# A change to a kernel

A Trainium2 kernel in raw Bass. Each change is traced through the code before it is run; then its result is given, and at the end why.

## The inputs

From the reference program:

~~~python
kernel_name = 'mk_prb_d2_jaxref_r4_d24a75'
~~~

The reference program's inputs, by name, type and shape:

~~~text
L0_attn_x: float32 [2, 2048, 256]
L0_attn_Wq: float32 [256, 256]
L0_attn_bq: float32 [256]
L0_attn_Wk: float32 [256, 256]
L0_attn_bk: float32 [256]
L0_attn_Wv: float32 [256, 256]
L0_attn_bv: float32 [256]
L0_attn_gamma: float32 [256]
L0_attn_beta: float32 [256]
L0_ffn_Wr: float32 [256, 8]
L0_ffn_br: float32 [8]
L0_ffn_W1: float32 [8, 256, 256]
L0_ffn_b1: float32 [8, 256]
L0_ffn_W2: float32 [8, 256, 256]
L0_ffn_b2: float32 [8, 256]
L1_attn_w_qkv: float32 [256, 768]
L1_attn_w_proj: float32 [256, 256]
L1_ffn_router_weight: float32 [16, 256]
L1_ffn_e_bias: float32 [16]
L1_ffn_gate_w: float32 [16, 128, 256]
L1_ffn_up_w: float32 [16, 128, 256]
L1_ffn_down_w: float32 [16, 256, 128]
L1_ffn_sh_gate_w: float32 [256, 256]
L1_ffn_sh_up_w: float32 [256, 256]
L1_ffn_sh_down_w: float32 [256, 256]
~~~

## The kernel

This version passes the check below. Parts that the changes do not touch are left out, as marked.

~~~python
from contextlib import ExitStack
import concourse.bass as bass
from concourse import mybir
P = 128
ALU = mybir.AluOpType
ACT = mybir.ActivationFunctionType
AX = mybir.AxisListType
F32 = mybir.dt.float32
BF16 = mybir.dt.bfloat16
I32 = mybir.dt.int32
U32 = mybir.dt.uint32
class Steps:
# ... lines 13 to 26 left out
        self.last = [0] * lanes
# ... lines 28 to 31 left out
        self.last[lane] = self.n
# ... lines 33 to 42 left out
def wait(eng, sem, value):
    if not (isinstance(value, int) and value <= 0):
        eng.wait_ge(sem, value)
# ... lines 46 to 539 left out
def attention(nc, qs_dram, ks_dram, vs_dram, kbias_dram, mask_dram, att_dram, slots_dram, x_dram, xn_dram, ffn_dram, gamma, x1_dram,
# ... lines 541 to 570 left out
    last = [max(g for g in range(NG) if groups[g][0] == qb) for qb in range(NB)]
# ... lines 572 to 633 left out
    cut = sb("c_cut", [P, W1])
# ... lines 635 to 670 left out
    rows_in = sem("c_rows_in")
# ... lines 672 to 687 left out
    with nc.Block() as block:
        @block.sync
        def _(sp):
# ... lines 691 to 705 left out
            def rows(m, qb):
# ... lines 707 to 710 left out
                for hh in range(HQ):
                    sp.dma_start(qa[rest_at[hh]:rest_at[hh] + 3, m % 2, hh, qb * QB:(qb + 1) * QB].rearrange("c (t n) -> c t n", n=P),
                                 mT[12 * hh:12 * hh + 12, :]).then_inc(rows_in, 16)
# ... lines 714 to 796 left out
        def _(pe):
# ... lines 798 to 811 left out
            for kind, n, a, hh in steps:
# ... lines 813 to 829 left out
                elif kind == "score":
# ... lines 831 to 833 left out
                    if hh == 0 and (a == 0 or groups[a - 1][0] != qb):
                        pe.wait_ge(rows_in, (n * NB + qb + 1) * 64)
# ... lines 836 to 877 left out
        def _(dve):
# ... lines 879 to 949 left out
            for j, (kind, n, a, hh) in enumerate(steps):
# ... lines 951 to 986 left out
                elif kind == "rows":
                    dve.wait_ge(mturn_ok, n * NB + a + 1)
                    wait(dve, rows_in, (n * NB + a) * 64)
# ... lines 990 to 1310 left out
    consts, counted, taken = sem("r_consts"), sem("r_counted"), sem("r_taken")
# ... lines 1312 to 1633 left out
            def take_values(n, bm, r):
                wait(dve, u_ok, n + 1)
                wait(dve, w_ok, n)
                nc.vector.tensor_copy(ttb[:], pu[:]).then_inc(uc_ok, 1)
            def divide(n, bm, r):
                s = r % 2
                if n == 0:
                    dve.wait_ge(c_ok, 1)
                wait(dve, ex_ok, n * 2 + 2)
                nc.vector.tensor_tensor(rs[:, s:s + 1], sums[:, r, 0:1], sums[:, r, 1:2], ALU.add).then_inc(rs_ok, 1)
                wait(dve, rs_ok, n * 2 + 1)
                nc.vector.reciprocal(rs[:, s:s + 1], rs[:, s:s + 1]).then_inc(rs_ok, 1)
                wait(dve, rs_ok, n * 2 + 2)
                wait(dve, w_ok, n + 1)
                nc.vector.tensor_scalar(tsc[:], pw[:, 0:32], rs[:, s:s + 1], None, ALU.mult).then_inc(ts_ok, 1)
                wait(dve, ts_ok, n + 1)
                dst = tbd[:, bass.ds(n, 1), :][:, 0]
                nc.vector.tensor_tensor(dst.rearrange("p (h d) -> p h d", h=2), tsc[:].rearrange("p (h d) -> p h d", h=2),
                                        over(bmask[:], 16), ALU.mult).then_inc(o_ok, 1)
            staggered(dve, NPR, DEPTH, [(2, take_counts), (2, normalise_marks), (1, maximum), (1, shift_marks), (4, divide), (3, take_values), (2, route)], 4)
def scatter(nc, dst, index, src):
    return nc.gpsimd.indirect_dma_start(out=dst, out_offset=bass.IndirectOffsetOnAxis(ap=index.bitcast(U32), axis=0), in_=src,
                                        in_offset=None)
def inverse(nc, KTb, Vb, VTb, tbd, W, comb, rank, ends, ahead, place, share, owner, rows_dram, xrows, slots_dram, early, TOPK, NPR, ITERS,
            ctx):
    sb = lambda name, shape, dt=F32: ctx.enter_context(nc.sbuf_tensor(name, shape, dt))
    ps = lambda name, shape, dt=F32: ctx.enter_context(nc.psum_tensor(name, shape, dt))
    sem = lambda name: nc.alloc_semaphore(name=name)
    NG, M = NPR // 4, VTb.shape[2]
    two = [slice(h * M, (h + 1) * M) for h in range(2)]
    At, X = (sb(f"i_{n}", [P, NPR, M]) for n in ("At", "X"))
    B3 = sb("i_B3", [P, NPR, M])
    eye = sb("i_eye", [P, M])
    eyes = sb("i_eyes", [P, 3, M])
    NR, E = comb.shape[1], comb.shape[2]
    NT = owner.shape[1]
    C = xrows.shape[2] - 16
    chain = sem("r_chain2")
    tiles_i = sb("r_tiles_i", [1, NT], I32)
    tiles_f = sb("r_tiles_f", [1, NT])
    by = sb("r_by2", [P, NR, E])
    placef = sb("r_placef2", [P, NR])
    before = sb("r_before", [1, NT, E])
    ownerf = sb("r_ownerf", [1, NT])
    consts, share_ok, tag_ok, sent = (sem(f"r_{n}") for n in ("consts2", "share_ok", "tag_ok", "sent"))
    chain_p = sem("r_chain_p")
    pm = ps("i_pm", [P, 2 * NG, 4 * P])
    pq = pm[:, :, 0:4 * M].rearrange("p b (k m) -> p b k m", m=M)
    id0, eye_ok, mm_ok, dv_ok, ac_ok, w_ok = (
        sem(f"i_{n}") for n in ("id0", "eye_ok", "mm_ok", "dv_ok", "ac_ok", "w_ok"))
    rows_in = [sem(f"r_rows_in{i}") for i in range(2)]
    with nc.Block() as block:
        @block.sync
        def _(sp):
            for i, part in enumerate((slice(0, NR // 4), slice(NR // 4, NR))):
                sp.dma_start(xrows[:, part, 0:C], rows_dram.rearrange("(n p) c -> p n c", p=P)[:, part]).then_inc(rows_in[i], 16)
        @block.gpsimd
        def _(pool):
            nc.gpsimd.memset(eye[:], 0.0).then_inc(id0, 1)
            for h in range(2):
                pool.wait_ge(id0, h + 1)
                nc.gpsimd.affine_select(out=eye[:], in_=eye[:], compare_op=ALU.not_equal, fill=1.0, base=-h * M,
                                        pattern=[[-1, M]], channel_multiplier=1).then_inc(id0, 1)
            pool.wait_ge(id0, 3)
            for i, v in enumerate((7.0, 15.0, 13.0)):
                nc.gpsimd.tensor_scalar(eyes[:, i, :], eye[:], v, None, ALU.mult).then_inc(eye_ok, 1)
            step = Steps(pool, chain_p)
            step(nc.gpsimd.iota(tiles_i[:], pattern=[[1, NT]], base=0, channel_multiplier=0))
            nc.gpsimd.tensor_copy(tiles_f[:], tiles_i[:]).then_inc(consts, 1)
            nc.gpsimd.memset(xrows[:, :, C:], 0.0).then_inc(tag_ok, 1)
            pool.wait_ge(tag_ok, 1)
            for k in range(-(-early // NR)):
                if k:
                    pool.wait_ge(sent, 16 * k * NR)
                nc.gpsimd.iota(xrows[:].bitcast(I32)[:, :, C:C + 1], pattern=[[P * TOPK, NR], [1, 1]], base=k,
                               channel_multiplier=TOPK).then_inc(tag_ok, 1)
                wait(pool, share_ok, k)
                nc.gpsimd.tensor_copy(xrows[:, :, C + 1:C + 2], share[:, k].unsqueeze(2)).then_inc(tag_ok, 1)
                pool.wait_ge(tag_ok, 2 * k + 3)
                for t in range(min(NR, early - k * NR)):
                    if k == 0 and t in (0, NR // 4):
                        pool.wait_ge(rows_in[t // (NR // 4)], 16)
                    scatter(nc, slots_dram, place[:, k, t:t + 1], xrows[:, t, :]).then_inc(sent, 16)
            pool.wait_ge(sent, 16 * early)
        @block.tensor
        def _(pe):
            def iteration(it):
                plan = ((KTb, Vb), (Vb, KTb), (At, X), (At, X), (VTb, B3), (B3, VTb))
                for i, (lhs, rhs) in enumerate(plan):
                    for g in range(NG):
                        dv = {0: 0, 1: 0, 2: 1, 3: 2, 4: 3, 5: 3}[i]
                        ac = {0: 0, 1: 0, 2: 1, 3: 1, 4: 1, 5: 1}[i]
                        if dv == 0:
                            wait(pe, dv_ok, it * (3 * NG))
                            wait(pe, ac_ok, it * (3 * NG))
                        else:
                            pe.wait_ge(dv_ok, it * (3 * NG) + ((dv - 1) * NG + g + 1))
                            pe.wait_ge(ac_ok, it * (3 * NG) + ((ac - 1) * NG + g + 1))
                        if i == 5:
                            pe.wait_ge(dv_ok, it * (3 * NG) + (2 * NG + g + 1))
                        for k in range(4):
                            n = g * 4 + k
                            for h in two:
                                mm = nc.tensor.matmul(pq[h, (i % 2) * NG + g, k, :], lhs[h, n, :], rhs[h, n, :],
                                                      start=True, stop=True, tile_position=(h.start, h.start))
                        mm.then_inc(mm_ok, 1)
            for it in range(ITERS):
                iteration(it)
            pe.wait_ge(ac_ok, ITERS * 3 * NG)
            pe.wait_ge(dv_ok, ITERS * 3 * NG)
            for n in range(NPR):
                for h in two:
                    mm = nc.tensor.matmul(pm[h, 0, n * 32:(n + 1) * 32], VTb[h, n, :], tbd[h, n, :], start=True, stop=True,
                                          tile_position=(h.start, h.start))
            mm.then_inc(w_ok, 1)
        @block.scalar
        def _(act):
            for it in range(ITERS):
                for i, dst, scale in ((1, At, 1.0), (4, Vb, 0.25), (5, VTb, 0.25)):
                    for g in range(NG):
                        act.wait_ge(mm_ok, it * (6 * NG) + (i * NG + g + 1))
                        nc.scalar.activation(dst[:, g * 4:g * 4 + 4, :], pq[:, (i % 2) * NG + g], ACT.Copy,
                                             scale=scale).then_inc(ac_ok, 1)
            act.wait_ge(w_ok, 1)
            nc.scalar.copy(W[:].rearrange("p n e -> p (n e)"), pm[:, 0]).then_inc(ac_ok, 1)
            act.wait_ge(ac_ok, ITERS * 3 * NG + 1)
        @block.vector
        def _(dve):
            dve.wait_ge(eye_ok, 3)
            lanes = Lanes(dve, chain, 2)
            tt, ts = nc.vector.tensor_tensor, nc.vector.tensor_scalar
            def both(operation, *operands):
                lanes.join(1)
                lanes(0, operation, *operands)
                lanes.last[1] = lanes.last[0]
            def of_choice(dst, val, k):
                both(nc.vector.scalar_tensor_tensor, by[:], rank[:, 0], float(k), val, ALU.is_equal, ALU.mult)
                both(nc.vector.tensor_reduce, dst, by[:], AX.X, ALU.add)
            def find_place_and_share(k):
                of_choice(placef[:], ahead[:].rearrange("p e t -> p t e"), k)
                both(nc.vector.tensor_copy, place[:, k], placef[:])
                of_choice(share[:, k], comb[:], k)
                lanes.join(0)
                dve.sem_inc(share_ok, 1)
            def compare_owners():
                dve.wait_ge(consts, 1)
                both(tt, before[:], ends[0:1, :].unsqueeze(1).to_broadcast([1, NT, E]), over(tiles_f[:], E), ALU.is_le)
            def find_owners():
                both(nc.vector.tensor_reduce, ownerf[:], before[:], AX.X, ALU.add)
                both(ts, ownerf[:], ownerf[:], float(E - 1), None, ALU.min)
                both(nc.vector.tensor_copy, owner[:], ownerf[:])
                lanes.join(0)
            def polynomial(it, i, dst, e):
                for g in range(NG):
                    dve.wait_ge(mm_ok, it * (6 * NG) + (i * NG + g + 1))
                    nc.vector.scalar_tensor_tensor(dst[:, g * 4:g * 4 + 4, :], pq[:, (i % 2) * NG + g], -1.0,
                                                   eyes[:, e:e + 1, :].to_broadcast([P, 4, M]), ALU.mult,
                                                   ALU.add).then_inc(dv_ok, 1)
            for it in range(ITERS):
                for i, dst, e in ((0, X, 0), (2, X, 1), (3, B3, 2)):
                    polynomial(it, i, dst, e)
                if it + 1 < TOPK:
                    find_place_and_share(it + 1)
                elif it + 1 == TOPK:
                    compare_owners()
                elif it == TOPK:
                    find_owners()
def kernel1(nc, QT, KS, W, wproj, x1_dram, load_ahead, place, share, xrows, slots_dram, early, B, T, C, M, D, ctx):
# ... lines 1802 to 1826 left out
    tag_ok, sent = sem("k_tag_ok"), sem("k_sent")
# ... lines 1828 to 1832 left out
    with nc.Block() as block:
# ... lines 1834 to 1842 left out
        def _(pool):
# ... lines 1844 to 1850 left out
            per = -(-(TOPK * NR - early) // N)
            def send(n, u, s):
                for i in range(early + n * per, min(early + n * per + per, TOPK * NR)):
                    k, t = i // NR, i % NR
                    if t == 0:
                        wait(pool, sent, 16 * (i - early))
# ... lines 1857 to 1859 left out
                        pool.wait_ge(tag_ok, 2 * (k - early // NR + (early % NR == 0)))
                    scatter(nc, slots_dram, place[:, k, t:t + 1], xrows[:, t, :]).then_inc(sent, 16)
# ... lines 1862 to 1866 left out
            wait(pool, sent, 16 * (TOPK * NR - early))
# ... lines 1868 to 1981 left out
    py = ps[:, 4:8].rearrange("p (s b) (t c) -> p s (b t) c", s=2, c=C)
# ... lines 1983 to 2152 left out
                    nc.vector.tensor_copy(hT[:, m % 2], phT[:, m % 2]).then_inc(ht_ok, 1)
                m = n - 3
                if 0 <= m < NU:
                    dve.wait_ge(yp_ok, m + 1)
                    if m >= YB:
                        dve.wait_ge(back[m % YB], 32 * (m // YB))
                    dve.wait_ge(kept, m + 1)
                    tt(yr[:, m % YB], pyr[:, m % 2], tags[:, 2 * m:2 * m + 2, 1:2].to_broadcast([P, 2, C]), ALU.mult).then_inc(yr_ok, 1)
            step = Steps(dve, summed)
            def gate(q):
                dve.wait_ge(s_ok, q + 1)
                dve.wait_ge(u_ok, q + 1)
                if q >= 2:
                    dve.wait_ge(y_ok, 2 * (q - 1))
                tt(sh[:, q % 2], pg[:, q % 2, 1, :], ssg[:, q % 2], ALU.mult).then_inc(h_ok, 1)
            def add_routed(c, ranks):
                s = c % 2
                if ranks[0] == 0:
                    dve.wait_ge(y4_in[s], 16 * (c // 2 + 1))
                for k in ranks:
                    step(tt(result(c), result(c), by_half(y4[:, s, :, k * C:(k + 1) * C]), ALU.add))
            def add_shared(c):
                for h in range(2):
                    dve.wait_ge(y_ok, 2 * (NSH * (c + 1) - 1) + h + 1)
                    tt(result(c, h), result(c, h), by_half(py[:, c % 2, h * TH:(h + 1) * TH]), ALU.add).then_inc(o_ok, 1)
            for q in range(NQ + 1):
                if q < NQ:
                    gate(q)
                if q >= 1:
                    c, e = divmod(q - 1, NSH)
                    if e == 0:
                        add_routed(c, (0, 1))
                    else:
                        add_routed(c, (2, 3))
                        add_shared(c)
def two_layers(nc, x, Wq, bq, Wk, bk, Wv, bv, gamma, beta, Wr, br, W1, b1, W2, b2, w_qkv, w_proj, router_wT, e_bias,
               gate_w, up_w, down_w, sh_gate_w, sh_up_w, sh_down_w, out):
    B, T, C = x.shape
    N = B * T
    HEADS, HV = 16, 32
    DA = C // HEADS
    NQ = B * HEADS // 4
    NPR = B * HEADS // 2
    M, ITERS = 64, 6
    E, GROUPS, TOP_GROUPS, TOP_K, SCALE = 16, 4, 2, 4, 2.5
    I = gate_w.shape[2]
    NSH = sh_gate_w.shape[1]
    flat = lambda a: a.rearrange("b t c -> (b t) c")
    dram = lambda name, shape, dt=F32: nc.dram_tensor(name, shape, dt).ap()
    xn = dram("s_xn", [N, C])
    mask = dram("s_mask", [P, N // P])
    kbias = dram("s_kbias", [B * HEADS, T], BF16)
    qs = dram("s_qs", [2, B * C, 3, T], BF16)
    ks = dram("s_ks", [2, B * C, 3, T], BF16)
    vs = dram("s_vs", [NQ, P, T // P, 4, HV])
    ffn = dram("s_ffn", [N, C])
    att = dram("s_att", [P, NQ, T // P, 4 * DA])
    x1 = dram("s_x1", [N, C])
    XW = C + 16
    NSLOT = -(-(N * TOP_K + E * (P - 1)) // P // 8) * 8
    rows_dram = dram("s_rows", [N, C])
    turned = dram("s_turned", [N // 512, P, C // P, 512])
    slots = dram("s_slots", [NSLOT * P, XW])
    parts = dram("s_parts", [N * TOP_K + NSLOT * P, C])
    w = dict(Wq=Wq, Wk=Wk, Wv=Wv, bq=bq, bk=bk, bv=bv, Wr=Wr, br=br, W1=W1, b1=b1, W2=W2, b2=b2)
    rows = lambda a: a.rearrange("f c s t -> f (c s) t")
    with ExitStack() as kept:
        QT = kept.enter_context(nc.sbuf_tensor("QT", [P, B * C // P, T], F32))
        ahead_r, ahead = (QT[:, i * C // P:(i + 1) * C // P].rearrange("p k t -> p (k t)").rearrange("p (n t c) -> p n t c", t=4, c=C)
                          for i in range(2))
        with nc.cleanup_on_exit():
            with ExitStack() as first:
                shared, load = first_weights(nc, w, beta, C, Wr.shape[1], first)
                with ExitStack() as c:
                    norm_and_project(nc, flat(x), xn, mask, kbias, w, shared, load, QT, qs, ks, vs, ffn, B, T, C, HEADS, HV, c)
            with ExitStack() as c:
                attention(nc, rows(qs), rows(ks), vs, kbias, mask, att, slots, flat(x), xn, ffn, gamma, x1, ahead, ahead_r,
                          B, T, C, HEADS, HV, c)
        with nc.cleanup_on_exit():
            with ExitStack() as layer:
# ... lines 2233 to 2239 stand in the diff
                    W = sb("W", [P, NPR, 32])
                    xrows = sb("x_rows", [P, N // P, XW])
                    KT = xrows[:].rearrange("p n c -> p (n c)")[:, 0:B * C // P * T].rearrange("p (a t) -> p a t", t=T)
                    with ExitStack() as k23:
                        s2 = lambda name, shape: k23.enter_context(nc.sbuf_tensor(name, shape, F32))
                        comb = s2("comb", [P, N // P, E])
                        rank = s2("r_rank", [P, 2, N // P, E])
                        ends = s2("r_ends", [P, E])
                        slots_ahead = s2("r_ahead", [P, E, N // P])
                        picked = k23.enter_context(nc.sbuf_tensor("r_picked", [P, N // P, E], BF16))
                        tbd = s2("tbd", [P, NPR, 32])
                        k2T, inv, invT = (s2(n, [P, NPR, P]) for n in ("k2T", "inv", "invT"))
                        unused = [a[:].rearrange("p n c -> p (n c)")[:, NPR * M:].rearrange("p (t c) -> p t c", c=P) for a in (k2T, inv)]
                        stacked = [a[:].rearrange("p n c -> p (n c)")[:, 0:NPR * M].rearrange("p (n m) -> p n m", m=M) for a in (k2T, inv, invT)]
                        with ExitStack() as kv:
                            s3 = lambda name, shape: kv.enter_context(nc.sbuf_tensor(name, shape, F32))
                            V1 = s3("V1", [P, B, NPR // B, T // P, 32])
                            QL, KL = (s3(n, [P, B * C // P, M]) for n in ("QL", "KL"))
                            qbd = s3("qbd", [P, NPR, P])
                            with ExitStack() as c:
                                join_and_project(nc, flat(x), xn, att, ffn, gamma, x1, rows_dram, turned, w_qkv, router_wT, ahead, QT, KT, V1,
                                                 QL, KL, comb, (k2T, inv, invT, qbd), B, T, C, M, c)
                            with ExitStack() as c:
                                landmarks_and_kernel3(nc, QL, KL, KS, *stacked, qbd, KT, V1[:].rearrange("p b q t e -> p (b q) t e"), tbd, unused, e_bias, comb, rank, picked, ends, slots_ahead, place, share, GROUPS,
                                        TOP_GROUPS, TOP_K, SCALE, T, M, DA, NPR, c)
                        with ExitStack() as c:
                            inverse(nc, *stacked, tbd, W, comb, rank, ends, slots_ahead, place, share, owner, rows_dram, xrows, slots, EARLY, TOP_K, NPR, ITERS, c)
                    gu, d, w_in, load = expert_weights(nc, gate_w, up_w, down_w, sh_gate_w, sh_up_w, sh_down_w, C, I, E, NSH, lm)
                    with ExitStack() as c:
                        kernel1(nc, QT, KS, W, w_proj, x1, load, place, share, xrows, slots, EARLY, B, T, C, M, DA, c)
                    with ExitStack() as c:
                        experts(nc, turned, gu, d, w_in, owner, xrows, QT, slots, parts, flat(out), N, C, I, E, NSH, TOP_K, c)
_INS = ['L0_attn_x', 'L0_attn_Wq', 'L0_attn_bq', 'L0_attn_Wk', 'L0_attn_bk', 'L0_attn_Wv', 'L0_attn_bv',
        'L0_attn_gamma', 'L0_attn_beta', 'L0_ffn_Wr', 'L0_ffn_br', 'L0_ffn_W1', 'L0_ffn_b1', 'L0_ffn_W2', 'L0_ffn_b2',
        'L1_attn_w_qkv', 'L1_attn_w_proj', 'L1_ffn_router_weight', 'L1_ffn_e_bias', 'L1_ffn_gate_w', 'L1_ffn_up_w',
        'L1_ffn_down_w', 'L1_ffn_sh_gate_w', 'L1_ffn_sh_up_w', 'L1_ffn_sh_down_w']
def kernel(**inputs):
    import numpy as _np
    import concourse.bacc as _bacc
    from concourse import mybir as _mybir
    from concourse.bass_utils import run_bass_kernel_spmd as _run
    a = {n: _np.asarray(inputs[n]) for n in _INS}
    C = a['L0_attn_x'].shape[2]
    I = a['L1_ffn_gate_w'].shape[1]
    a['L1_ffn_router_weight'] = a['L1_ffn_router_weight'].T
    for n in ('gate', 'up'):
        a[f'L1_ffn_{n}_w'] = a[f'L1_ffn_{n}_w'].transpose(2, 0, 1)
        a[f'L1_ffn_sh_{n}_w'] = a[f'L1_ffn_sh_{n}_w'].T.reshape(C, -1, I)
    a['L1_ffn_down_w'] = a['L1_ffn_down_w'].transpose(2, 0, 1)
    a['L1_ffn_sh_down_w'] = a['L1_ffn_sh_down_w'].reshape(C, -1, I).transpose(2, 1, 0)
    nc = _bacc.Bacc("TRN2", target_bir_lowering=False, num_devices=1)
    arrays, args = {}, []
    for name in _INS:
        v = _np.ascontiguousarray(a[name])
        arrays[f"in_{name}_dram"] = v
        args.append(nc.dram_tensor(f"in_{name}_dram", v.shape, _mybir.dt.from_np(v.dtype), kind="ExternalInput").ap())
    shape = a['L0_attn_x'].shape
    args.append(nc.dram_tensor("out_0_dram", shape, _mybir.dt.float32, kind="ExternalOutput").ap())
    two_layers(nc, *args)
    r = _run(nc, [arrays], core_ids=[0])
    return r.results[0]["out_0_dram"]
~~~

## The check

Each version is built for the chip and then run in the instruction-level simulator with its race detector on. The run must end, and the outputs must be finite and agree with the reference within bounds. A version can fail by a data race, a semaphore race, a deadlock, NaN or inf, wrong values, a read of memory that it has not written, or a refusal by the build. The simulator fills memory that was never written with NaN and refuses most reads of bytes that still belong to an earlier tile.

## Change 1, to the kernel above

~~~diff
--- before.py
+++ after.py
@@ -2233,7 +2233,7 @@
                 place = layer.enter_context(nc.sbuf_tensor("place", [P, TOP_K, N // P], I32))
                 share = layer.enter_context(nc.sbuf_tensor("share", [P, TOP_K, N // P], F32))
                 owner = layer.enter_context(nc.sbuf_tensor("owner", [1, NSLOT], I32))
-                EARLY = 64
+                EARLY = 0
                 with ExitStack() as lm:
                     sb = lambda name, shape: lm.enter_context(nc.sbuf_tensor(name, shape, F32))
                     KS = sb("KS", [P, B * C // P, M])
~~~

### Trace

1. The diff has one hunk in `two_layers`: `EARLY = 64` becomes `EARLY = 0`. The value enters `inverse` as `early`, where it touches semaphores `sent`, `tag_ok`, `share_ok` and `r_rows_in0/1` and buffers `xrows`, `place`, `share`. It also enters `kernel1`, where it touches `k_tag_ok`, `k_sent`, `per` and indices i, k, t. No shape changes.

2. Pool in `inverse`. `for k in range(-(-early // NR))` gives -(-0 // NR) = 0, so there are no trips. What vanishes: `pool.wait_ge(sent, 16 * k * NR)` at k = 1, the iota into column C, `wait(pool, share_ok, k)`, the copy into C+1, `pool.wait_ge(tag_ok, 2 * k + 3)`, all 64 scatters, and `pool.wait_ge(rows_in[t // (NR // 4)], 16)` for t = 0 and t = NR // 4. What stays: the memset of `xrows[:, :, C:]`, `tag_ok` >= 1, and a last wait.

3. That last wait is `pool.wait_ge(sent, 16 * early)`, now for 0. Is a zero threshold harmful? A semaphore at 0 already meets >= 0, so nothing blocks. The helper `wait` skips such values, but as an economy: no printed line makes zero illegal.

4. Does Pool still get `place` and `share` ordered for `kernel1`? DVE runs `find_place_and_share(k)` for k = 1, 2, 3 (it = 0, 1, 2), and each ends with `lanes.join(0)` before `dve.sem_inc(share_ok, 1)`. The later `compare_owners` and `find_owners` also run, with a closing join. These engine writes therefore have completion waits on DVE before its block part ends. The unused `share_ok` count reaches 3 and blocks nobody. Rank 0 was made in an earlier block.

5. Arithmetic in `kernel1`. `per = -(-(TOPK * NR - early) // N)` becomes the ceiling of 4·NR / N. For n = 0 the range starts at i = 0: k = 0, t = 0, and `wait(pool, sent, 16 * (i - early))` is for 0 and skipped. At i = NR, k = 1, the wait is 16·NR, which the NR scatters of rank 0 supply. At i = 3·NR the wait is 48·NR, again equal to the scatters issued. The last index is 4·NR - 1, and the final `wait(pool, sent, 16 * (TOPK * NR - early))` is 64·NR. Counts agree.

6. Tags: `tag_ok` is awaited at 2 * (k - 0 + 1), so 2, 4, 6, 8 for k = 0..3. Two tag writes at each t == 0 would meet that. Lines 1857 to 1859 are left out, so the increments are not seen. The term `(early % NR == 0)` does cover a start on a rank boundary, so no hang follows from the printed lines.

7. Who fills columns 0:C of `xrows`? SP in `inverse`: `sp.dma_start(xrows[:, part, 0:C], ...).then_inc(rows_in[i], 16)`, for tiles 0..NR//4-1 and NR//4..NR-1. SP has no wait after these. The only waits on this `rows_in` stood inside the Pool loop of step 2. Act waits `mm_ok`, `w_ok`, `ac_ok`; PE waits `dv_ok`, `ac_ok`; DVE waits `eye_ok`, `mm_ok`, `consts` and its chain. None concerns `rows_in`, which is local to `inverse` and is not an argument of `kernel1`.

8. Does the end of the block close it? SP reaches the end once it has issued both DMAs. The Trainium skill's page on DMA says that the ordering a kernel author has is the completion semaphore, and that the same queue or engine does not order transfers. An engine meeting at a block end orders SP's issue, not landing. The code treats its other transfers so: `pool.wait_ge(sent, 16 * early)` closes the scatters by hand.

9. First reader: `scatter(nc, slots_dram, place[:, k, t:t + 1], xrows[:, t, :])` in `kernel1`, with i = 0, reads `xrows[:, 0, 0:C]` from DRAM-loaded bytes. Its waits are on `k_sent` and `k_tag_ok`, neither reached through the load. At t = NR // 4 the second load's bytes are read, likewise unguarded. In time, six iterations of the inverse usually let the load finish, so values would probably be right; a race detector judges order, not luck.

10. Secondary: on leaving `nc.cleanup_on_exit()` the `rows_in` increments also have no wait of their own before semaphores are cleared. That comes later than the scatter's read.

11. Weighing: index arithmetic, tags and place/share ordering hold as far as printed. The SP load of `xrows` has lost both its completion waits, and the scatters in `kernel1` read those bytes. The forecast is a data race on `xrows`, DMA write against indirect DMA read, ahead of any semaphore-clear complaint. The residual doubt is whether the block end also waits for DMAs.

Verdict before the run: it fails with a data race (chance of passing: 12 in 100).

### Result

The version failed with a data race.

~~~text
RaceCondition: Single-core race (core 0)
READ(x_rows) without proper synchronization with prior op WRITE(x_rows) that updates r_rows_in0 to 16, but this READ only waited on r_rows_in0 >= 0 since its last clear or decrement (64 increments before that are not counted). Both are SDMA packets (numbered per (queue, engine) ring, over the whole run, in the order their producers registered them): prior is packets on HWDGE queue of SP (qSPDynamicHW) engines 0,1,2,3,4,5,6,7,8,9,10,11,12,13,14,15 (#549 on engine 0); current is packets on SWDGE queue 0 (qPoolDynamic) engines 0,1,2,3,4,5,6,7,8,9,10,11,12,13,14,15 (#54 on engine 0): different DMA [cut]
Prior Instruction I-18422 :  SP DMACopy out=[dt.float32@x_rows_set:[[8704, 128], [272, 8], [1, 256]]] in=[dt.float32@s_rows_set:[[256, 128], [32768, 8], [1, 256]]] queue=qSPDynamicHW mode=Copy oob_is_err=True cce_op=AluOpType.bypass single_packet=False ant_dge_precooked=True  update:S[r_rows_in0]+=16
Current Instruction I-20397 :  PL DMACopy out=[dt.float32@s_slots_set:[[272, 18432], [1, 272]]] in=[dt.float32@x_rows_set:[[8704, 128], [1, 272]], dt.uint32@place_set:[[128, 128], [1, 1]], R[Pool_last_index_20395]] queue=qPoolDynamic mode=Copy oob_is_err=True cce_op=AluOpType.bypass single_packet=False ant_dge_precooked=False  update:S[k_sent]+=16
~~~

## Trying a fix

Steps 7 to 9 found it: the prior write is SP's `xrows` load, and the read is a `kernel1` scatter, incrementing `k_sent`, with `r_rows_in0` waited only to 0. Pool needs both `rows_in` waits outside the `early` loop; `inverse`'s tail has both semaphores in scope.

~~~diff
--- before.py
+++ after.py
@@ -1715,4 +1715,6 @@
                         pool.wait_ge(rows_in[t // (NR // 4)], 16)
                     scatter(nc, slots_dram, place[:, k, t:t + 1], xrows[:, t, :]).then_inc(sent, 16)
+            for loaded in rows_in:
+                pool.wait_ge(loaded, 16)
             pool.wait_ge(sent, 16 * early)
         @block.tensor
~~~

Each load raises its own semaphore by 16 once, so both waits are met and count every byte of columns 0:C before Pool issues any scatter of `kernel1`. SP waits for nothing here, so no cycle forms, and no space is added. The risk left is the path for rank 0 in `kernel1`: its tag writes stand on left-out lines and may hide a second fault, though the printed counts fit. Chance of passing: 86 in 100.

The patched version passed the check.

The run confirms that the load was the fault and that the left-out tag lines hid no second one under this check; the patched version was not run on a chip. The patch cures: Pool has both full counts before `kernel1` scatters, and `EARLY = 0` stays. Waits on SP after its two loads look like another place; no run tested that.

## Why change 1 failed

The deciding rule is the Trainium skill's, on the DMA page: only the full completion increment shows that data has landed, and neither a queue nor an engine orders a DMA's read after an earlier DMA's write. Before the change, the waits at t = 0 and t = NR // 4 of k = 0 protected both loads. A chip is exposed too: the inverse between load and scatter may leave the loads time to land, but without the waits nothing in the printed code ensures it; neither version was run on a chip.

The trace in hindsight. The forecast was right, by the real cause. Steps 7 to 9 decided it, and they hold. Recounted with NR = 8704 / 272 = 32: each rank has 32 scatters, the waits at i = 32 and 96 are for 512 and 1536, and the last is 16 × 128 = 2048, as step 5 says.

Step 11's doubt is settled: the block end did not order the DMA for the checker. Step 3 is borne out, since the patched version keeps `pool.wait_ge(sent, 16 * early)` for 0 and passes. Step 6 rested on left-out tag lines and step 4 on an unseen maker of rank 0; the pass shows no fault in either. Step 9's "values would probably be right" was a guess that no run tested. Step 10's increments without a wait of their own are gone in the patched version, where Pool waits for both.

To carry over. When a constant shrinks a loop to no trips, list every wait inside it and check whether that wait also ordered an access after the loop, in the same block or a later one. The end of a block does not show that a DMA issued by SP has landed, so a later access to the bytes that it writes must still be ordered after its completion, as by a wait for its full count.
